# Starting each group's routed-expert stream from inside the block pipeline, with paced scatters and an earlier switch to the tail buffers

A Trainium2 kernel in Tile, reviewed for correctness before it was run.

## The reference

~~~python
import numpy as np
import jax
import jax.numpy as jnp
def _softmax(x, axis=-1):
    return jax.nn.softmax(x, axis=axis)
def _gelu(x):
    return jax.nn.gelu(x, approximate=True)
def _silu(x):
    return jax.nn.silu(x)
def _sigmoid(x):
    return jax.nn.sigmoid(x)
def _layernorm(x, axis=-1, eps=1e-05):
    m = jnp.mean(x, axis=axis, keepdims=True)
    v = jnp.var(x, axis=axis, keepdims=True)
    return (x - m) / jnp.sqrt(v + eps)
def _scatter_add(tgt, idx, src, axis=0):
    return tgt.at[idx].add(src)
def _segment_sum(src, seg, n):
    return jax.ops.segment_sum(src, seg, n)
kernel_name = 'mk_seq_preln_d1_jaxref_r4_e4cb5b'
def setup_inputs(seed: int=0):
    np.random.seed(seed)
    _w = jnp.asarray
    def _L0_attn_setup():
        import jax, jax.numpy as jnp
        import numpy as np
        LN_EPS = 1e-05
        WKV_EPS = 1e-08
        def _layernorm(x, g, b):
            mu = jnp.mean(x, axis=-1, keepdims=True)
            var = jnp.mean((x - mu) ** 2, axis=-1, keepdims=True)
            return (x - mu) * jax.lax.rsqrt(var + LN_EPS) * g + b
        def _time_mix(xn, Wr, Ww, Wk, Wv, Wo, time_decay):
            r = jax.nn.sigmoid(jnp.einsum('bsd,ed->bse', xn, Wr))
            w = -jnp.exp(jnp.einsum('bsd,ed->bse', xn, Ww))
            k = jnp.einsum('bsd,ed->bse', xn, Wk)
            v = jnp.einsum('bsd,ed->bse', xn, Wv)
            ewk = jnp.exp(w + k)
            decay = jnp.exp(time_decay)
            def step(carry, inp):
                num, den = carry
                e, vt = inp
                num = decay * num + e * vt
                den = decay * den + e
                wkv = num / (den + WKV_EPS)
                return ((num, den), wkv)
            B, S, D = xn.shape
            init = (jnp.zeros((B, D), xn.dtype), jnp.zeros((B, D), xn.dtype))
            (num_f, den_f), wkv = jax.lax.scan(step, init, (jnp.swapaxes(ewk, 0, 1), jnp.swapaxes(v, 0, 1)))
            wkv = jnp.swapaxes(wkv, 0, 1)
            out = jnp.einsum('bsd,ed->bse', r * wkv, Wo)
            final_state = jnp.stack([num_f, den_f], axis=1)
            return (out, final_state)
        def _channel_mix(xn, Wkey, Wval, Wrec):
            k = jnp.einsum('bsd,fd->bsf', xn, Wkey)
            k = jnp.square(jax.nn.relu(k))
            v = jnp.einsum('bsf,df->bsd', k, Wval)
            r = jax.nn.sigmoid(jnp.einsum('bsd,ed->bse', xn, Wrec))
            return r * v
        def _reference_tuple_inner(x, ln1_g, ln1_b, ln2_g, ln2_b, Wr, Ww, Wk, Wv, Wo, time_decay, time_first, Wkey, Wval, Wrec):
            tm, new_state = _time_mix(_layernorm(x, ln1_g, ln1_b), Wr, Ww, Wk, Wv, Wo, time_decay)
            x = x + tm
            x = x + _channel_mix(_layernorm(x, ln2_g, ln2_b), Wkey, Wval, Wrec)
            return (x, new_state)
        key = jax.random.key(seed)
        ks = jax.random.split(key, 16)
        B, S, D, F = (4, 512, 256, 1024)
        xavier_d = float(np.sqrt(6.0 / (D + D)))
        xavier_df = float(np.sqrt(6.0 / (D + F)))
        u = lambda k, sh, s: jax.random.uniform(k, sh, jnp.float32, -s, s)
        return {'x': jax.random.normal(ks[0], (B, S, D), jnp.float32), 'ln1_g': jnp.ones((D,), jnp.float32), 'ln1_b': jnp.zeros((D,), jnp.float32), 'ln2_g': jnp.ones((D,), jnp.float32), 'ln2_b': jnp.zeros((D,), jnp.float32), 'Wr': u(ks[1], (D, D), xavier_d), 'Ww': u(ks[2], (D, D), xavier_d), 'Wk': u(ks[3], (D, D), xavier_d), 'Wv': u(ks[4], (D, D), xavier_d), 'Wo': u(ks[5], (D, D), xavier_d), 'time_decay': jax.random.uniform(ks[6], (D,), jnp.float32, -1.0, 0.0), 'time_first': jax.random.uniform(ks[7], (D,), jnp.float32, -1.0, 1.0), 'Wkey': u(ks[8], (F, D), xavier_df), 'Wval': u(ks[9], (D, F), xavier_df), 'Wrec': u(ks[10], (D, D), xavier_d)}
    _L0_attn_in = _L0_attn_setup()
    def _L0_ffn_setup():
        import jax, jax.numpy as jnp
        import numpy as np
        DMODEL = 256
        N_EXPERTS = 32
        EXPERT_SIZE = 128
        N_HEADS = 4
        WEIGHT_SCALE = 1.0
        key = jax.random.key(seed)
        k0, k1, k2, k3 = jax.random.split(key, 4)
        x = jax.random.normal(k0, (2, 512, DMODEL), dtype=jnp.float32)
        expert_sel = jax.random.normal(k1, (N_EXPERTS, DMODEL), dtype=jnp.float32) * DMODEL ** (-0.5)
        keys = jax.random.normal(k2, (N_EXPERTS, DMODEL, EXPERT_SIZE), dtype=jnp.float32) * DMODEL ** (-0.5)
        values = jax.random.normal(k3, (N_EXPERTS, EXPERT_SIZE, DMODEL), dtype=jnp.float32) * (N_EXPERTS * EXPERT_SIZE) ** (-0.5)
        return {'x': x, 'expert_sel': expert_sel, 'keys': keys, 'values': values}
    _L0_ffn_in = _L0_ffn_setup()
    _d = {'L0_attn_x': _L0_attn_in['x'], 'L0_attn_ln1_g': _L0_attn_in['ln1_g'], 'L0_attn_ln1_b': _L0_attn_in['ln1_b'], 'L0_attn_ln2_g': _L0_attn_in['ln2_g'], 'L0_attn_ln2_b': _L0_attn_in['ln2_b'], 'L0_attn_Wr': _L0_attn_in['Wr'], 'L0_attn_Ww': _L0_attn_in['Ww'], 'L0_attn_Wk': _L0_attn_in['Wk'], 'L0_attn_Wv': _L0_attn_in['Wv'], 'L0_attn_Wo': _L0_attn_in['Wo'], 'L0_attn_time_decay': _L0_attn_in['time_decay'], 'L0_attn_time_first': _L0_attn_in['time_first'], 'L0_attn_Wkey': _L0_attn_in['Wkey'], 'L0_attn_Wval': _L0_attn_in['Wval'], 'L0_attn_Wrec': _L0_attn_in['Wrec'], 'L0_ffn_expert_sel': _L0_ffn_in['expert_sel'], 'L0_ffn_keys': _L0_ffn_in['keys'], 'L0_ffn_values': _L0_ffn_in['values']}
    _x0 = _d['L0_attn_x']
    _d['L0_attn_x'] = jax.random.normal(jax.random.fold_in(jax.random.key(seed), 1), (8, 1024, 256), dtype=_x0.dtype)
    del _x0
    return _d
def reference(L0_attn_x, L0_attn_ln1_g, L0_attn_ln1_b, L0_attn_ln2_g, L0_attn_ln2_b, L0_attn_Wr, L0_attn_Ww, L0_attn_Wk, L0_attn_Wv, L0_attn_Wo, L0_attn_time_decay, L0_attn_time_first, L0_attn_Wkey, L0_attn_Wval, L0_attn_Wrec, L0_ffn_expert_sel, L0_ffn_keys, L0_ffn_values):
    def _L0_attn_ref(x, ln1_g, ln1_b, ln2_g, ln2_b, Wr, Ww, Wk, Wv, Wo, time_decay, time_first, Wkey, Wval, Wrec):
        import jax, jax.numpy as jnp
        import numpy as np
        LN_EPS = 1e-05
        WKV_EPS = 1e-08
        def _layernorm(x, g, b):
            mu = jnp.mean(x, axis=-1, keepdims=True)
            var = jnp.mean((x - mu) ** 2, axis=-1, keepdims=True)
            return (x - mu) * jax.lax.rsqrt(var + LN_EPS) * g + b
        def _time_mix(xn, Wr, Ww, Wk, Wv, Wo, time_decay):
            r = jax.nn.sigmoid(jnp.einsum('bsd,ed->bse', xn, Wr))
            w = -jnp.exp(jnp.einsum('bsd,ed->bse', xn, Ww))
            k = jnp.einsum('bsd,ed->bse', xn, Wk)
            v = jnp.einsum('bsd,ed->bse', xn, Wv)
            ewk = jnp.exp(w + k)
            decay = jnp.exp(time_decay)
            def step(carry, inp):
                num, den = carry
                e, vt = inp
                num = decay * num + e * vt
                den = decay * den + e
                wkv = num / (den + WKV_EPS)
                return ((num, den), wkv)
            B, S, D = xn.shape
            init = (jnp.zeros((B, D), xn.dtype), jnp.zeros((B, D), xn.dtype))
            (num_f, den_f), wkv = jax.lax.scan(step, init, (jnp.swapaxes(ewk, 0, 1), jnp.swapaxes(v, 0, 1)))
            wkv = jnp.swapaxes(wkv, 0, 1)
            out = jnp.einsum('bsd,ed->bse', r * wkv, Wo)
            final_state = jnp.stack([num_f, den_f], axis=1)
            return (out, final_state)
        def _channel_mix(xn, Wkey, Wval, Wrec):
            k = jnp.einsum('bsd,fd->bsf', xn, Wkey)
            k = jnp.square(jax.nn.relu(k))
            v = jnp.einsum('bsf,df->bsd', k, Wval)
            r = jax.nn.sigmoid(jnp.einsum('bsd,ed->bse', xn, Wrec))
            return r * v
        def _reference_tuple_inner(x, ln1_g, ln1_b, ln2_g, ln2_b, Wr, Ww, Wk, Wv, Wo, time_decay, time_first, Wkey, Wval, Wrec):
            tm, new_state = _time_mix(_layernorm(x, ln1_g, ln1_b), Wr, Ww, Wk, Wv, Wo, time_decay)
            x = x + tm
            x = x + _channel_mix(_layernorm(x, ln2_g, ln2_b), Wkey, Wval, Wrec)
            return (x, new_state)
        return _reference_tuple_inner(x, ln1_g, ln1_b, ln2_g, ln2_b, Wr, Ww, Wk, Wv, Wo, time_decay, time_first, Wkey, Wval, Wrec)[0]
    def _L0_ffn_ref(x, expert_sel, keys, values):
        import jax, jax.numpy as jnp
        import numpy as np
        DMODEL = 256
        N_EXPERTS = 32
        EXPERT_SIZE = 128
        N_HEADS = 4
        WEIGHT_SCALE = 1.0
        B, S, D = x.shape
        xt = x.reshape(-1, D)
        N = xt.shape[0]
        sel_logits = jnp.einsum('nd,ed->ne', xt, expert_sel)
        gates = jax.nn.sigmoid(sel_logits)
        sel_val, sel_idx = jax.lax.top_k(gates, N_HEADS)
        gate_full = jnp.zeros_like(gates).at[jnp.arange(N)[:, None], sel_idx].set(sel_val)
        scores = jax.nn.relu(jnp.einsum('nd,edf->nef', xt, keys))
        scores = scores * gate_full[:, :, None]
        out = jnp.einsum('nef,efv->nv', scores, values)
        return out.reshape(B, S, -1)
    x = L0_attn_x
    x = x + _L0_attn_ref(_layernorm(x, axis=-1), L0_attn_ln1_g, L0_attn_ln1_b, L0_attn_ln2_g, L0_attn_ln2_b, L0_attn_Wr, L0_attn_Ww, L0_attn_Wk, L0_attn_Wv, L0_attn_Wo, L0_attn_time_decay, L0_attn_time_first, L0_attn_Wkey, L0_attn_Wval, L0_attn_Wrec)
    x = x + _L0_ffn_ref(_layernorm(x, axis=-1), L0_ffn_expert_sel, L0_ffn_keys, L0_ffn_values)
    return x
_drawn_inputs = setup_inputs
def setup_inputs(seed=0):
    import zlib
    import numpy as np
    out = dict(_drawn_inputs(seed))
    spreads = {'L0_attn_ln1_g': (1.0, 0.2),
     'L0_attn_ln1_b': (0.0, 0.1),
     'L0_attn_ln2_g': (1.0, 0.2),
     'L0_attn_ln2_b': (0.0, 0.288)}
    factors = {}
    for name, (base, spread) in spreads.items():
        noise = np.random.default_rng([zlib.crc32(name.encode()), seed]).standard_normal(out[name].shape)
        drawn = base * np.exp(spread * noise) if base else spread * noise
        out[name] = jnp.asarray(drawn.astype(out[name].dtype))
    for name, factor in factors.items():
        out[name] = (out[name] * factor).astype(out[name].dtype)
    return out
~~~

## The kernel before

This version passed the check below.

Parts that the change does not touch are left out, as marked.

~~~python
from contextlib import ExitStack
import concourse.bass as bass
import concourse.tile as tile
from concourse import mybir
from concourse._compat import with_exitstack
from concourse.masks import make_identity
F32 = mybir.dt.float32
BF16 = mybir.dt.bfloat16
U32 = mybir.dt.uint32
I32 = mybir.dt.int32
AF = mybir.ActivationFunctionType
ALU = mybir.AluOpType
AX = mybir.AxisListType
PSUM = bass.MemoryType.PSUM
DRAM = bass.MemoryType.DRAM
ET = mybir.EngineType
P = 128
EPS = 1e-5
WKV_EPS = 1e-8
TOP = 4
PAD = 4
TAGS = 8
NOWHERE = float(1 << 20)
RUN = 8
TS = 256
GROUPS = ((10, 6, 2.2, 4, 0.5), (5, 4, 1.6, 4, 0.7), (1, 2, 1.0, 2, 1.0))
# ... lines 27 to 38 left out
):
    nc = tc.nc
    B, S, D = x.shape
    F = w_key.shape[-1]
    NE = w_exp.shape[1]
    KC = D // P
    FC = F // P
    TB = 512
    NT = TB // P
    NB = S // TB
    SJ = TS // P
    DX = D + TAGS
    EW = KC * P + D
    const = ctx.enter_context(tc.tile_pool(name="const", bufs=1))
    keep = ctx.enter_context(tc.tile_pool(name="keep", bufs=1))
    p1 = ctx.enter_context(tc.tile_pool(name="p1", bufs=1))
    p2 = ctx.enter_context(tc.tile_pool(name="p2", bufs=2))
    p3 = ctx.enter_context(tc.tile_pool(name="p3", bufs=3))
    p4 = ctx.enter_context(tc.tile_pool(name="p4", bufs=4))
    p16 = ctx.enter_context(tc.tile_pool(name="p16", bufs=16))
    ps_a = ctx.enter_context(tc.tile_pool(name="ps_a", bufs=4, space=PSUM))
    ps_c = ctx.enter_context(tc.tile_pool(name="ps_c", bufs=4, space=PSUM))
    dram = ctx.enter_context(tc.tile_pool(name="dram", bufs=1, space=DRAM))
    blocks = [(b, n) for b in range(B) for n in range(NB)]
    groups, first = [], 0
    for size, *_ in GROUPS:
        groups.append(list(range(first, first + size)))
        first += size
    assert first == len(blocks)
    group_of = {i: g for g, members in enumerate(groups) for i in members}
    def load(i):
        b, n = blocks[i]
        xt = p3.tile([P, NT, D], F32, tag="x", name=f"x_{i}")
# ... lines 72 to 77 left out
    ident = const.tile([P, P], F32, name="ident")
    make_identity(nc, ident)
    nhalf = const.tile([P, NT], F32, name="nhalf")
    nc.gpsimd.memset(nhalf, -0.5)
    csb = const.tile([P, 5, KC], F32, name="csb")
    nc.scalar.dma_start(out=csb, in_=cols)
    att = const.tile([P, 6, KC, D], F32, name="att")
# ... lines 85 to 87 left out
    wkey = const.tile([P, KC, F], F32, name="wkey")
    nc.sync.dma_start(out=wkey, in_=w_key.rearrange("(c p) f -> p c f", p=P))
    wval = const.tile([P, FC, D], F32, name="wval")
    nc.sync.dma_start(out=wval, in_=w_val.rearrange("(c p) d -> p c d", p=P))
    wsel = const.tile([P, KC, NE], F32, name="wsel")
    nc.scalar.dma_start(out=wsel, in_=w_sel.rearrange("(c p) e -> p c e", p=P))
    wexp = const.tile([P, NE, EW], F32, name="wexp")
# ... lines 95 to 97 left out
    W_R, W_W, W_K, W_V, W_O, W_REC = range(6)
    edec = const.tile([P, KC], F32, name="edec")
    nc.scalar.activation(edec, csb[:, 4, :], AF.Exp)
    ones = const.tile([P, P], BF16, name="ones")
    nc.gpsimd.memset(ones, 1.0)
    before = const.tile([P, P], BF16, name="before")
# ... lines 104 to 107 left out
    for g, members in enumerate(groups):
        gt = len(members) * TB
        r = const.tile([P, NE], F32, name=f"region1_{g}")
        nc.gpsimd.iota(
# ... lines 112 to 114 left out
            channel_multiplier=0,
            allow_small_or_imprecise_dtypes=True,
        )
        region1.append(r)
        n_tiles.append(gt * TOP // TS + NE // 2)
        regions.append(NE * (gt + TS))
        xs.append(dram.tile([regions[g] + TS, DX], F32, name=f"xs_{g}"))
        ys.append(dram.tile([gt * TOP, D], F32, name=f"ys_{g}"))
    tile_no = const.tile([P, 1], F32, name="tile_no")
    nc.gpsimd.iota(
        tile_no, pattern=[[0, 1]], base=0, channel_multiplier=1, allow_small_or_imprecise_dtypes=True
    )
    place = const.tile([P, NT], F32, name="place")
    nc.gpsimd.iota(
# ... lines 129 to 131 left out
        channel_multiplier=TOP,
        allow_small_or_imprecise_dtypes=True,
    )
    acc_d = [dram.tile([TB, D], F32, name=f"acc_{i}") for i in range(len(blocks))]
# ... lines 136 to 139 left out
    def clear(g):
        zeros = p2.tile([P, DX], F32, tag="g", name=f"zeros_{g}")
# ... lines 142 to 145 left out
        for j in range(SJ):
            fills.append(
                nc.sync.dma_start(
                    out=front_rows[:, j * P : (j + 1) * P, :].rearrange("e p d -> p e d"),
                    in_=zeros[:, None, :].to_broadcast([P, NE, DX]),
                )
            )
            fills.append(
                nc.sync.dma_start(
                    out=xs[g][regions[g] + j * P : regions[g] + (j + 1) * P, :], in_=zeros
                )
            )
        for fill in fills:
            apart("scatter", g, fill)
    def moments(src, i, k):
        mv = p2.tile([P, NT, 2], F32, tag="mv", name=f"mv_{i}_{k}")
        for t in range(NT):
            st = p3.tile([P, 6], F32, tag="st", name=f"st_{i}_{k}_{t}")
# ... lines 164 to 166 left out
    def rsqrt(var, i, k):
        ve = p2.tile([P, NT], F32, tag="ve", name=f"ve_{i}_{k}")
        if i < 2 and k in "abc":
            nc.gpsimd.tensor_scalar(ve, var, EPS, None, ALU.add)
            rs = p2.tile([P, NT], F32, tag=f"rs_{k}", name=f"rs_{i}_{k}")
# ... lines 172 to 174 left out
        bits = p2.tile([P, NT], I32, tag="bits", name=f"bits_{i}_{k}")
        nc.vector.tensor_scalar(bits, ve.bitcast(I32), 1, None, ALU.logical_shift_right)
        rs = p2.tile([P, NT], F32, tag=f"rs_{k}", name=f"rs_{i}_{k}")
        nc.vector.tensor_scalar(rs.bitcast(I32), bits, -1.0, float(0x5F3759DF), ALU.mult, ALU.add)
        step = p2.tile([P, NT], F32, tag="step", name=f"step_{i}_{k}")
# ... lines 180 to 192 left out
    def transposed(src, c, i, k):
        ps = ps_a.tile([P, TB], F32, tag="a", name=f"tr_{i}_{k}_{c}")
# ... lines 195 to 197 left out
    def project(w, rhs, i, k):
        ps = ps_a.tile([P, TB], F32, tag="a", name=f"pj_{i}_{k}")
# ... lines 200 to 203 left out
    routed = {}
    stores = {g: [] for g in range(len(groups))}
    def norm_a(i):
        m = mine[i]
        xa = p2.tile([P, NT, D], F32, tag="xa", name=f"xa_{i}")
        mv, rs = norm(m["x"], xa, i, "a")
        vb = p2.tile([P, NT], F32, tag="vb", name=f"vb_{i}")
# ... lines 211 to 214 left out
    def norm_b(i):
        m = mine[i]
        xn = p2.tile([P, NT, D], F32, tag="xn", name=f"xn1_{i}")
# ... lines 218 to 222 left out
    def turn_b(i):
        m = mine[i]
        xT = p3.tile([P, KC, TB], F32, tag="xT", name=f"xT1_{i}")
# ... lines 226 to 231 left out
    def mix_wk(i, c):
        m = mine[i]
        if c == 0:
            m["rw"] = p1.tile([P, KC, TB], F32, tag="rw", name=f"rw_{i}")
            m["tail"] = p2.tile([P, 2, KC], F32, tag="tail", name=f"tail_{i}")
        es = slice(c * P, (c + 1) * P)
        ps = project(lambda k: att[:, W_W, k, es], m["xT1"], i, f"w{c}")
        ek = p2.tile([P, TB], F32, tag="ek", name=f"ek_{i}_{c}")
# ... lines 240 to 244 left out
    def mix_vr(i, c):
# ... lines 246 to 248 left out
        ev = p2.tile([P, TB], F32, tag="ev", name=f"ev_{i}_{c}")
# ... lines 250 to 253 left out
    def mix_scan(i, c):
        n = blocks[i][1]
        m = mine[i]
        ek, ev, rc, tail = m["ek", c], m["ev", c], m["rw"][:, c, :], m["tail"]
        last = mine[i - 1]["tail"] if n else None
        num0 = last[:, 0, c : c + 1] if n else 0.0
        den0 = last[:, 1, c : c + 1] if n else 0.0
        decay = edec[:, c : c + 1].to_broadcast([P, TB])
        nc.vector.tensor_tensor_scan(ek, decay, ek, den0, ALU.mult, ALU.add)
# ... lines 263 to 270 left out
    def mix_out(i):
        m = mine[i]
        rw = m["rw"]
        for h in range(NT // 2):
            ps = ps_a.tile([P, 2, D], F32, tag="a", name=f"tm_{i}_{h}")
# ... lines 276 to 287 left out
    def scale_shift(src, i, k):
        mv = moments(src, i, k)
        rs = rsqrt(mv[:, :, 1], i, k)
        nb = p2.tile([P, NT], F32, tag=f"nb_{k}", name=f"nb_{i}_{k}")
# ... lines 292 to 304 left out
    def apply_c(i):
        m = mine[i]
        m["xn2"] = p2.tile([P, NT, D], F32, tag="xn", name=f"xn2_{i}")
        apply(m["xa"], m["xn2"], *m["c"])
    def turn_c(i):
        m = mine[i]
        xT = p3.tile([P, KC, TB], F32, tag="xT", name=f"xT2_{i}")
# ... lines 312 to 317 left out
    def receptance(i):
# ... lines 319 to 321 left out
        for h in range(NT // 2):
            ps = ps_a.tile([P, 2, D], F32, tag="a", name=f"rec_{i}_{h}")
# ... lines 324 to 333 left out
            sg = p2.tile([P, 2, D], F32, tag="sg", name=f"sg_{i}_{h}")
            nc.scalar.activation(sg, ps, AF.Tanh, scale=0.5)
            m["sg"].append(sg)
        m["cm"] = [ps_c.tile([P, 2, D], F32, tag="c", name=f"cm_{i}_{h}") for h in range(NT // 2)]
    def keys_of(i, f):
        m = mine[i]
        ps = project(lambda k: wkey[:, k, f * P : (f + 1) * P], m["xT2"], i, f"f{f}")
        k2 = p3.tile([P, TB], F32, tag="k2", name=f"k2_{i}_{f}")
# ... lines 342 to 344 left out
    def values_of(i, f):
        m = mine[i]
        k2 = m.pop(("k2", f))
        for t in range(NT):
            nc.tensor.matmul(
                m["cm"][t // 2][:, t % 2, :],
                k2[:, t * P : (t + 1) * P],
                wval[:, f, :],
                start=(f == 0 and t % 2 == 0),
                stop=(f == FC - 1),
                skip_group_check=True,
            )
    def channel(i, f):
# ... lines 358 to 372 left out
    def apply_d(i):
        m = mine[i]
        m["x3"] = p2.tile([P, NT, DX], F32, tag="x3", name=f"x3_{i}")
        apply(m["x"], m["x3"], *m["d"])
    def turn_d(i):
        m = mine[i]
        xT = p3.tile([P, KC, TB], F32, tag="xT", name=f"xT3_{i}")
# ... lines 380 to 382 left out
    def gates_of(i):
        m = mine[i]
        xT = m["xT3"]
        ps = ps_a.tile([P, NT, NE], F32, tag="a", name=f"lg_{i}")
# ... lines 387 to 395 left out
        el = p1.tile([P, NT, NE], F32, tag="el", name=f"el_{i}")
        nc.scalar.activation(el, ps, AF.Exp, scale=-1.0)
        nc.vector.tensor_scalar(el, el, 1.0, None, ALU.add)
        ga = p2.tile([P, NT, NE + PAD], F32, tag="ga", name=f"ga_{i}")
        nc.vector.memset(ga[:, :, NE:], -1.0)
        nc.vector.reciprocal(ga[:, :, :NE], el)
        m8 = p2.tile([P, NT, 8], F32, tag="m8", name=f"m8_{i}")
        rp = p1.tile([P, NT, NE + PAD], F32, tag="rp", name=f"rp_{i}")
# ... lines 404 to 408 left out
        chosen = p2.tile([P, NT, NE], BF16, tag="chosen", name=f"chosen_{i}")
        nc.vector.tensor_tensor(chosen, ga[:, :, :NE], rp[:, :, :NE], ALU.not_equal)
        m["ga"], m["chosen"] = ga, chosen
    def rows_of(i):
# ... lines 413 to 415 left out
        ps = ps_a.tile([P, NT, NE], F32, tag="a", name=f"rank_{i}")
        prior = counted.get(g)
        nc.tensor.matmul(ps, before, chosen, start=True, stop=False, skip_group_check=True)
        for s in range(1, NT):
            nc.tensor.matmul(
# ... lines 421 to 423 left out
                start=False,
                stop=(s == NT - 1 and prior is None),
                skip_group_check=True,
            )
        total = p2.tile([P, NT, NE], BF16, tag="total", name=f"total_{i}")
        if prior is not None:
            nc.tensor.matmul(ps, ones, prior, start=False, stop=True, skip_group_check=True)
        key = p2.tile([P, NT, NE], F32, tag="key", name=f"key_{i}")
        nc.vector.tensor_tensor(key, ps, region1[g][:, None, :].to_broadcast([P, NT, NE]), ALU.add)
        nc.vector.tensor_tensor(key, key, chosen, ALU.mult)
        k8 = p2.tile([P, NT, 8], F32, tag="k8", name=f"k8_{i}")
        for t in range(NT):
            nc.vector.max(k8[:, t, :], key[:, t, :])
        tc.keep_in_program_order(
            nc.vector.tensor_scalar(
                m["x3"][:, :, D], place, float(groups[g].index(i) * TB * TOP), None, ALU.add
            )
        )
        nc.vector.tensor_copy(m["x3"][:, :, D + 1 :], k8[:, :, : TAGS - 1])
        row = p2.tile([P, NT, TOP], U32, tag="row", name=f"row_{i}")
        nc.vector.tensor_scalar(row, k8[:, :, :TOP], -1.0, None, ALU.add)
        chosen_sum = p2.tile([P, NE], F32, tag="csum", name=f"csum_{i}")
# ... lines 446 to 450 left out
        m["row"], m["key"], m["k8"] = row, key, k8
    waiting = []
    own_names = set()
    def scatter(i):
        waiting.extend((i, t, k) for t in range(NT) for k in range(TOP))
    def behind_others(s):
        own_names.add(s.ins.name)
        for other in reversed(nc.cur_bb.bb.instructions):
            if other.engine == ET.Pool and other.name not in own_names:
                tc.add_manual_dep(
# ... lines 461 to 465 left out
                return
    def post(count):
        for i, t, k in waiting[:count]:
            m = mine[i]
            g = group_of[i]
# ... lines 471 to 475 left out
            )
            apart("scatter", g, s)
            behind_others(s)
        del waiting[:count]
    def gates_by_row(i):
        m = mine[i]
        eq = p1.tile([P, NT, NE], F32, tag="eq", name=f"eq_{i}")
        gate = keep.tile([P, NT, TOP], F32, name=f"gate_{i}")
# ... lines 484 to 490 left out
    tables = {}
    blocks_over = []
    def tile_table(g):
        T = n_tiles[g]
        H = TS // 2
        assert T <= P
        scratch = p2.tile([P, NT * D], F32, tag="xn", name=f"scratch_{g}")
        taken = [0]
        def small(shape, name, dtype=F32):
            size = 1
            for n in shape:
                size *= n
            words = size // 2 if dtype == BF16 else size
            part = scratch[:, taken[0] : taken[0] + words]
            taken[0] += words
            part = part if dtype == F32 else part.bitcast(dtype)
            return part.rearrange("p (a b) -> p a b", a=shape[0]) if len(shape) == 2 else part
        ps = ps_a.tile([P, NE], F32, tag="a", name=f"count_{g}")
        nc.tensor.matmul(ps, ones, counted[g][:, 0, :], start=True, stop=True)
        up = small([NE], "up", I32)
        nc.vector.tensor_scalar(up, ps, float(H - 1), None, ALU.add)
# ... lines 512 to 576 left out
        yield
        stride = len(groups[g]) * TB + TS
        diag = small([2, P], "diag", BF16)
        ps = ps_a.tile([P, 2, P], F32, tag="a", name=f"all_{g}")
        for k in range(2):
            nc.vector.tensor_scalar(diag[:, k, :], ident, say[:, 0, k : k + 1], None, ALU.mult)
        nc.tensor.matmul(ps, ones, diag, start=True, stop=True)
        limit = p1.tile([P, 2, P], F32, tag="limit", name=f"limit_{g}")
        nc.vector.tensor_scalar(limit, ps, float(stride), float(stride + TS // 2), ALU.mult, ALU.add)
        ps = ps_a.tile([4, P], F32, tag="a", name=f"tr_say_{g}")
        nc.tensor.transpose(ps, say.rearrange("p a b -> p (a b)"), ident)
        table = keep.tile([4, P], I32, name=f"table_{g}")
        nc.vector.tensor_copy(table, ps)
        tables[g] = table, limit
    WHY = "made from counts that sum to the group's choices"
    def experts(g, pause):
        table, limit = tables[g]
        T = n_tiles[g]
        EXPERT, ROW = range(0, 4, 2)
# ... lines 596 to 598 left out
        def value(t, column, half, engine):
            start = t - t % RUN if t < whole_only else t - (t - whole_only) % RUN
            if (engine, start, column, half) not in ahead:
                stop = min(start + RUN, whole_only if t < whole_only else T)
                _, ahead[engine, start, column, half] = nc.values_load_multi_w_load_instructions(
                    table[column + half : column + half + 1, start:stop],
                    engines=[engine],
                    min_val=0,
                    max_val=most[column],
                    skip_runtime_bounds_check_because=WHY,
                )
            return ahead[engine, start, column, half][t - start]
        def parts(t):
            return [(0, 0, SJ)] if t < whole_only else [(j, j, j + 1) for j in range(SJ)]
        latest = {}
        def pinned(ins):
            before_it = latest.get(ins.ins.engine)
            if before_it is not None:
                tc.add_manual_dep(
                    ins.ins,
                    before_it,
                    mybir.DependencyInfo(mybir.DependencyClass.NoSync, mybir.DependencyReason.DATA),
                    reason="the tiles keep their order",
                )
            latest[ins.ins.engine] = ins.ins.name
            return ins
        def fetch(t):
            tag = "xT" if blocks_over and t % 2 else "xg"
            xg = p3.tile([P, SJ, DX], F32, tag=tag, name=f"xg_{g}_{t}")
            for half, j0, j1 in parts(t):
                at = value(t, ROW, half, ET.SP)
                n = j1 - j0
                source = xs[g][bass.ds(at, n * P), :].rearrange("(p j) d -> p j d", j=n)
                nc.sync.dma_start(out=xg[:, j0:j1, :], in_=source)
            return xg
        def places(t, xg):
            later = p2.tile([P, SJ, TOP], F32, tag="later", name=f"later_{g}_{t}")
            pinned(
                nc.vector.tensor_tensor(
                    later,
                    xg[:, :, D + 1 : D + 1 + TOP],
                    limit[:, :, t : t + 1].to_broadcast([P, SJ, TOP]),
                    ALU.is_gt,
                )
            )
            order = p2.tile([P, SJ], F32, tag="order", name=f"order_{g}_{t}")
            pinned(nc.vector.tensor_reduce(order, later, AX.X, ALU.add))
            to = p16.tile([P, SJ], U32, tag="to", name=f"to_{g}_{t}")
            pinned(nc.vector.tensor_tensor(to, order, xg[:, :, D], ALU.add))
            return to
        def keys(t):
            ks = []
            for half, _, _ in parts(t):
                e = value(t, EXPERT, half, ET.DVE)
                key = p4.tile([P, KC * P], F32, tag="key", name=f"key_{g}_{t}_{half}")
                pinned(nc.vector.tensor_copy(key, wexp[:, bass.ds(e, 1), : KC * P]))
                ks.append(key)
            return ks
        def turn(t, xg):
            ps = ps_a.tile([P, KC, TS], F32, tag="a", name=f"trx_{g}_{t}")
            for c in range(KC):
                for j in range(SJ):
                    last = pinned(
                        nc.tensor.transpose(
                            ps[:, c, j * P : (j + 1) * P], xg[:, j, c * P : (c + 1) * P], ident
                        )
                    )
            return ps, last
        def hidden(t, xgT, ks):
            ps = ps_a.tile([P, TS], F32, tag="a", name=f"ph_{g}_{t}")
            for key, (_, j0, j1) in zip(ks, parts(t)):
                cols = slice(j0 * P, j1 * P)
                for c in range(KC):
                    last = pinned(
                        nc.tensor.matmul(
                            ps[:, cols],
                            key[:, c * P : (c + 1) * P],
                            xgT[:, c, cols],
                            start=(c == 0),
                            stop=(c == KC - 1),
                        )
                    )
            return ps, last
        def result(t, hs):
            ps = ps_c.tile([P, SJ, D], F32, tag="c", name=f"po_{g}_{t}")
            for half, j0, j1 in parts(t):
                e = value(t, EXPERT, half, ET.PE)
                for j in range(j0, j1):
                    last = pinned(
                        nc.tensor.matmul(
                            ps[:, j, :],
                            hs[:, j * P : (j + 1) * P],
                            wexp[:, bass.ds(e, 1), KC * P :],
                            start=True,
                            stop=True,
                        )
                    )
            return ps, last
        def send(yg, to):
            for j in range(SJ):
                s = nc.gpsimd.indirect_dma_start(
                    out=ys[g],
                    out_offset=bass.IndirectOffsetOnAxis(ap=to[:, j : j + 1], axis=0),
                    in_=yg[:, j, :],
                    in_offset=None,
                    bounds_check=len(groups[g]) * TB * TOP - 1,
                    oob_is_err=False,
                )
                apart("store", g, s)
        def after(ins, pe):
            if pinned(ins) and pe is not None:
                tc.add_manual_dep(
                    ins.ins,
                    pe.ins.name,
                    mybir.DependencyInfo(mybir.DependencyClass.Sync, mybir.DependencyReason.DATA),
                    reason="one signal for three stages",
                )
        fetched, turned, made, ks, to = {}, {}, {}, {}, {}
        STAGE = 2
        coming = 0
        for step in range(T + 2 * STAGE):
            while coming < min(T, step + (5 if blocks_over else 3)):
                fetched[coming] = fetch(coming)
                coming += 1
            if step == 0:
                for _ in range(pause):
                    yield
            r, h = step - 2 * STAGE, step - STAGE
            signal = None
            if 0 <= r < T:
                po, signal = result(r, made.pop(r))
            if 0 <= h < T:
                ph, signal = hidden(h, turned.pop(h), ks.pop(h))
            if step < T:
                xg = fetched.pop(step)
                trx, signal = turn(step, xg)
            if step < T:
                xgT = turned[step] = p3.tile([P, KC, TS], F32, tag="xgT", name=f"xgT_{g}_{step}")
                move = nc.scalar.copy if g else nc.vector.tensor_copy
                after(move(xgT, trx), signal)
                to[step] = places(step, xg)
            if step < T:
                ks[step] = keys(step)
            if 0 <= h < T:
                hs = made[h] = p3.tile([P, TS], F32, tag="hs", name=f"hs_{g}_{h}")
                after(nc.scalar.activation(hs, ph, AF.Relu), signal)
            if 0 <= r < T:
                tag = "k2" if blocks_over and r % 2 else "yg"
                yg = p3.tile([P, SJ, D], F32, tag=tag, name=f"yg_{g}_{r}")
                after(nc.scalar.copy(yg, po), signal)
                send(yg, to.pop(r))
            yield
    def combine(g):
        parts = [(i, t) for i in groups[g] for t in range(NT)]
        got, sums = [], {}
        def begin(j):
            i, t = parts[j]
            if t == 0:
                sums[i] = p3.tile([P, NT, D], F32, tag="x", name=f"ac_{i}")
                nc.sync.dma_start(out=sums[i], in_=acc_d[i].rearrange("(t p) d -> p t d", p=P))
        def gather(j):
            i, t = parts[j]
            tags = ("g", "xn", "xa") if blocks_over else ("g",)
            g4 = p2.tile([P, TOP, D], F32, tag=tags[j % len(tags)], name=f"g_{i}_{t}")
            first = TOP * (groups[g].index(i) * TB + t * P)
            rows = ys[g][first : first + TOP * P, :].rearrange("(p k) d -> p k d", k=TOP)
            nc.sync.dma_start(out=g4, in_=rows)
            got.append((j, [g4[:, k, :] for k in range(TOP)]))
        def add():
            j, rows = got.pop(0)
            i, t = parts[j]
            ac = sums[i][:, t, :]
            for k, gk in enumerate(rows):
                nc.vector.scalar_tensor_tensor(
                    ac, gk, routed[i][:, t, k : k + 1], ac, ALU.mult, ALU.add
                )
            return j
        def end(j):
            i, t = parts[j]
            b, n = blocks[i]
            if i == total_blocks - 1:
                rows = out[b, n * TB + t * P : n * TB + (t + 1) * P, :]
                nc.sync.dma_start(out=rows, in_=sums[i][:, t, :])
            elif t == NT - 1:
                rows = out[b, n * TB : (n + 1) * TB, :].rearrange("(t p) d -> p t d", p=P)
                nc.sync.dma_start(out=rows, in_=sums[i])
        begin(0)
        yield
        added = []
        for j in range(len(parts)):
            if j + 1 < len(parts):
                begin(j + 1)
            gather(j)
            while len(got) > (5 if blocks_over else 1):
                added.append(add())
            while len(added) > 1:
                end(added.pop(0))
            yield
        while got or added:
            if got:
                added.append(add())
            if len(added) > 1 or not got:
                end(added.pop(0))
            yield
    total_blocks = len(blocks)
    background = []
    def advance():
        post(1)
        for entry in list(background):
            entry[1] += 1.0
            while entry[1] > 0.0:
                try:
                    entry[1] -= 1.0 / next(entry[0])
                except StopIteration:
                    background.remove(entry)
                    break
    def drain():
        while background:
            advance()
    def beside(stream):
        next(stream)
        background.append([stream, 0.0])
    def do(piece, i, *args):
        if 0 <= i < total_blocks:
            piece(i, *args)
    def period(i):
        do(norm_d, i - 1)
        if i:
            do(mix_wk, i + 1, 0)
        advance()
        do(turn_c, i)
        if i:
            do(mix_vr, i + 1, 0)
        advance()
        do(apply_d, i - 1)
        do(fetch_block, i + 2)
        do(receptance, i)
        advance()
        do(channel, i, 0)
        if i:
            do(mix_scan, i + 1, 0)
        advance()
        if i:
            do(mix_wk, i + 1, 1)
        do(turn_d, i - 1)
        do(norm_a, i + 2)
        advance()
        do(channel, i, 1)
        advance()
        if i:
            do(mix_vr, i + 1, 1)
        advance()
        do(channel, i, 2)
        do(mix_scan, i + 1, 1)
        advance()
        do(gates_of, i - 1)
        do(channel, i, 3)
        do(norm_b, i + 2)
        advance()
        do(channel, i, 4)
        advance()
        do(mix_out, i + 1)
        do(norm_c, i + 1)
        advance()
        do(channel, i, 5)
        do(rows_of, i - 1)
        do(scatter, i - 1)
        do(turn_b, i + 2)
        advance()
        do(channel, i, 6)
        advance()
        do(channel, i, 7)
        do(gates_by_row, i - 1)
        advance()
        do(apply_c, i + 1)
        do(channel_end, i)
        advance()
    STEPS = 16
    norm_a(0)
    norm_b(0)
    turn_b(0)
    mix_wk(0, 0)
    mix_vr(0, 0)
    norm_a(1)
    mix_wk(0, 1)
    mix_scan(0, 0)
    mix_vr(0, 1)
    norm_b(1)
    mix_scan(0, 1)
    turn_b(1)
    clear(0)
    mix_wk(1, 0)
    mix_vr(1, 0)
    mix_out(0)
    norm_c(0)
    mix_wk(1, 1)
    mix_vr(1, 1)
    apply_c(0)
    mix_scan(1, 0)
    done = set()
    def expert_group(g, wait, tiles, pause, sums):
        making = tile_table(g)
        next(making)
        for _ in range(wait):
            yield 1.0
        for _ in making:
            pass
        while g and ("tiles", g - 1) not in done:
            yield 1.0
        for _ in experts(g, 0 if g else 4):
            yield tiles
        done.add(("tiles", g))
        for _ in range(pause):
            yield 1.0
        while g and ("sums", g - 1) not in done:
            yield 1.0
        for _ in combine(g):
            yield sums
        done.add(("sums", g))
    for i in range(total_blocks + 1):
        for g, (size, *pace) in enumerate(GROUPS):
            if i == groups[g][-1] + 2:
                post(len(waiting))
                beside(expert_group(g, *pace))
        period(i)
        if i < 2:
            clear(i + 1)
        elif i < 6:
            load_experts(i - 2)
    blocks_over.append(True)
    post(len(waiting))
    beside(expert_group(len(groups) - 1, *GROUPS[-1][1:]))
    drain()
def kernel(
    L0_attn_x, L0_attn_ln1_g, L0_attn_ln1_b, L0_attn_ln2_g, L0_attn_ln2_b, L0_attn_Wr, L0_attn_Ww,
    L0_attn_Wk, L0_attn_Wv, L0_attn_Wo, L0_attn_time_decay, L0_attn_time_first, L0_attn_Wkey,
    L0_attn_Wval, L0_attn_Wrec, L0_ffn_expert_sel, L0_ffn_keys, L0_ffn_values,
):
    import numpy as np
    import concourse.bacc as bacc
    from concourse.bass_utils import run_bass_kernel_spmd
    a = np.asarray
    x = a(L0_attn_x)
    D = x.shape[-1]
    vectors = (L0_attn_ln1_g, L0_attn_ln1_b, L0_attn_ln2_g, L0_attn_ln2_b, L0_attn_time_decay)
    weights = (L0_attn_Wr, L0_attn_Ww, L0_attn_Wk, L0_attn_Wv, L0_attn_Wo, L0_attn_Wrec)
    keys = a(L0_ffn_keys)
    NE, _, ES = keys.shape
    given = {
        "x": x,
        "cols": np.stack([a(v) for v in vectors]).reshape(len(vectors), D // P, P).transpose(2, 0, 1),
        "w_att": np.stack([a(w).T for w in weights]),
        "w_key": a(L0_attn_Wkey).T,
        "w_val": a(L0_attn_Wval).T,
        "w_sel": a(L0_ffn_expert_sel).T,
        "w_exp": np.concatenate(
            [
                keys.reshape(NE, D // P, P, ES).transpose(2, 0, 1, 3).reshape(P, NE, -1),
                a(L0_ffn_values).transpose(1, 0, 2),
            ],
            axis=-1,
        ),
    }
    nc = bacc.Bacc("TRN2", target_bir_lowering=False, num_devices=1)
    arrays, args = {}, []
    for name, v in given.items():
        v = np.ascontiguousarray(v)
        arrays[f"in_{name}"] = v
        args.append(nc.dram_tensor(f"in_{name}", v.shape, mybir.dt.from_np(v.dtype), kind="ExternalInput").ap())
    args.append(nc.dram_tensor("out_0", x.shape, F32, kind="ExternalOutput").ap())
    with tile.TileContext(nc) as tc:
        rwkv_then_routed_experts(tc, *args)
    r = run_bass_kernel_spmd(nc, [arrays], core_ids=[0])
    return r.results[0]["out_0"]
~~~

## The change

The change starts a group's expert work as soon as its last block has been ranked, instead of waiting for a later block boundary. A new `route` step ranks the block, queues its scatters and launches `expert_group`. The full flush of queued scatters is replaced by a faster pace, four per `advance()`, when a group's last block is at the head of the queue. For the last blocks `route` runs slightly earlier, and the spare buffers behind `blocks_over` open before the final period, so that less work is left for the drain.

~~~diff
--- before.py
+++ after.py
@@ -802,9 +802,10 @@
             yield
     total_blocks = len(blocks)
     background = []
     def advance():
-        post(1)
+        last_of_group = waiting and waiting[0][0] in [members[-1] for members in groups]
+        post(4 if last_of_group else 1)
         for entry in list(background):
             entry[1] += 1.0
             while entry[1] > 0.0:
                 try:
@@ -820,8 +821,14 @@
         background.append([stream, 0.0])
     def do(piece, i, *args):
         if 0 <= i < total_blocks:
             piece(i, *args)
+    def route(i):
+        do(rows_of, i)
+        do(scatter, i)
+        for g, (_, *pace) in enumerate(GROUPS):
+            if i == groups[g][-1]:
+                beside(expert_group(g, *pace))
     def period(i):
         do(norm_d, i - 1)
         if i:
             do(mix_wk, i + 1, 0)
@@ -856,14 +863,16 @@
         do(norm_b, i + 2)
         advance()
         do(channel, i, 4)
         advance()
+        if i + 1 >= total_blocks:
+            route(i - 1)
         do(mix_out, i + 1)
         do(norm_c, i + 1)
         advance()
         do(channel, i, 5)
-        do(rows_of, i - 1)
-        do(scatter, i - 1)
+        if i + 1 < total_blocks:
+            route(i - 1)
         do(turn_b, i + 2)
         advance()
         do(channel, i, 6)
         advance()
@@ -915,20 +924,15 @@
         for _ in combine(g):
             yield sums
         done.add(("sums", g))
     for i in range(total_blocks + 1):
-        for g, (size, *pace) in enumerate(GROUPS):
-            if i == groups[g][-1] + 2:
-                post(len(waiting))
-                beside(expert_group(g, *pace))
+        if i == total_blocks:
+            blocks_over.append(True)
         period(i)
         if i < 2:
             clear(i + 1)
         elif i < 6:
             load_experts(i - 2)
-    blocks_over.append(True)
-    post(len(waiting))
-    beside(expert_group(len(groups) - 1, *GROUPS[-1][1:]))
     drain()
 def kernel(
     L0_attn_x, L0_attn_ln1_g, L0_attn_ln1_b, L0_attn_ln2_g, L0_attn_ln2_b, L0_attn_Wr, L0_attn_Ww,
     L0_attn_Wk, L0_attn_Wv, L0_attn_Wo, L0_attn_time_decay, L0_attn_time_first, L0_attn_Wkey,
~~~

## The check

The check is the build for the chip, then a run in the instruction-level simulator with its race detector on. The run must end, and the outputs must be finite and agree with the reference within bounds. The ways it can end:

A. it passes
B. a data race: two accesses to the same memory (SBUF, PSUM or DRAM) that nothing orders, a PSUM bank conflict among them
C. a semaphore race: a wait that different increments can meet, or an increment or clear that is not ordered with a wait and can change what the wait sees
D. deadlock or hang: instructions wait on each other for ever, whether the build finds the cycle, the simulator stops, or the run times out
E. NaN or inf turns up in an output or on the way
F. wrong values: finite, but they differ from the reference by more than the check allows
G. a read of memory that was never written or still holds another tile's data, or an access out of bounds
H. the build refuses the kernel: no space, an operand or instruction that the hardware rules do not allow, or a check of the builder such as low-precision accumulation
I. the chip stops the program with an error

## The review, before the run

**Order of scatters and fetches on `xs[g]` (least trusted).**
Scatters in `post` write `xs[g]`, and `fetch` reads it on the SP queue. Tile derives the order from program order, so a fetch waits only for scatters already emitted. A scatter emitted later becomes a write after that read. The old `post(len(waiting))` before `beside(expert_group(...))` put every scatter first. The new code relies on `post(4 if last_of_group else 1)` finishing within the `wait` steps.

The backlog decides this. `scatter` queues NT*TOP = 16 entries per block. `period` contains 15 calls of `advance()`, each posting one, so every block leaves one entry behind. When `route(9)` runs, 9 entries of block 8 are still queued ahead of block 9's 16.

`last_of_group` tests only `waiting[0][0]`, which is 8, so the pace stays at one. Counting advances k after `route(9)`:
- k=1..9 post block 8's remainder.
- k=10..13 post block 9, four at a time.

`expert_group(0)` has wait=6. Its first yield is spent in `beside`, and k=1..5 use the other five. At k=6 `making` finishes and `experts(0, 4)` starts. `fetch` 0, 1 and 2 are emitted before the `pause` yields, so the pause does not protect them. At 2.2 steps per advance, fetches 3..13 are emitted by k=12. At k=6, three scatters of block 8 and all 16 of block 9 have not been emitted.

Group 1 has the same shape. The tail `route(14)` comes one advance earlier, so 5 entries of block 13 precede block 14's 16. Posting lasts until k=9, but wait=4 starts the fetches at k=4. Group 2 is safe because it waits for `("tiles", 1)`.

**Do those fetches touch missing rows?**
Group 0 has 5120*4/32 = 640 rows per expert on average, apparently in rank order. Block 9 then holds roughly the last 64 ranks. Tiles 0..13 are whole 256-row tiles of the first few experts. The table code is hidden. However, any expert whose count rounds to an even number of 128-row halves has a whole tile reaching its last rank, and several of the first experts should.

`clear` fills only the front TS rows of each region and the tail, so missing rows are unwritten DRAM, which is NaN here. The NaN enters the transposes, the hidden products and `to`, which adds `xg[:, :, D]`. The true destination rows in `ys` are then never stored, and `combine` reads NaN there too. The dependencies are consistent, so the race detector has nothing to report.

**Deadlock over slots.**
- `x3_10` reuses `x3_8`, whose last scatters come at k=7..9. They wait for fetches 0..4, which need turns 0 and 1 and `places` 0 and 1. Both turns precede `turn_d(10)` in tag "a", so there is no cycle. The old version already had such late scatters for block 7.
- `scratch_0` in "xn" ends at k=6, before `norm_b(13)` needs the slot.
- `limit` has one buffer, and `limit_2` waits for group 1's last `places`. One "a" slot stays held and three remain, as before.
- "xT" in period 16: tiles 11 and 13 and `xT3_15` fill three slots. Fetch 15 waits for turn 11 and `places` 11, 17 for those of 13 and 19 for those of 15, so it proceeds.
- A `scratch_2` behind in-flight "xn" gathers waits for an add that does not depend on it.

**Tail buffers.**
An odd `xg` is 2112 bytes in a 4096-byte "xT" slot. `yg` matches "k2" at 2048 bytes, and `g4` matches "xn" and "xa" at 4096. No block work uses xn, xa or k2 for activations in period 16.

**Safe.**
`counted[g]` is updated in `rows_of` before `tile_table` reads it. `routed[i]` is set by `gates_by_row` long before `combine`. PSUM groups, dtypes and index arithmetic are unchanged.

Chances: A 8%, B 3%, C 1%, D 6%, E 60%, F 6%, G 14%, H 1%, I 1%.
Forecast: E.

## The result

The version produced NaN or inf.

~~~text
NonfiniteError: xs_0_119 has 19272 nan elements, 28.515625%
~~~

## The repair

A later version passed the same check. Against the failing version:

~~~diff
--- before.py
+++ after.py
@@ -906,18 +906,20 @@
     mix_scan(1, 0)
     done = set()
     def expert_group(g, wait, tiles, pause, sums):
         making = tile_table(g)
         next(making)
         for _ in range(wait):
             yield 1.0
         for _ in making:
             pass
+        while any(group_of[i] == g for i, _, _ in waiting):
+            yield 1.0
         while g and ("tiles", g - 1) not in done:
             yield 1.0
         for _ in experts(g, 0 if g else 4):
             yield tiles
         done.add(("tiles", g))
         for _ in range(pause):
             yield 1.0
         while g and ("sums", g - 1) not in done:
             yield 1.0
~~~

## Why

**The fault.** In program order, fetches from `xs[g]` come before scatters that write the same rows. The old loop ran `post(len(waiting))` directly before `beside(expert_group(g, *pace))`, so every queued scatter of the group was emitted before the stream that reads them. The change deletes that flush. `route` calls `scatter`, which only appends 16 entries to `waiting`, and then starts the stream. The paced `post(4 if last_of_group else 1)` has to empty the queue within the stream's `wait` steps, and it does not.

**The count for group 0.** `period` makes 15 calls of `advance()`. Each block queues NT*TOP = 16 entries and each call posts one, so one entry per block stays behind. At `route(9)`, 9 entries of block 8 are ahead of block 9's 16. The head of the queue is block 8 for nine calls, so the faster pace starts only at the tenth and the queue empties at the thirteenth.

With wait = 6, `beside` uses one yield and five calls use the rest. In the sixth call `experts` starts and emits fetches 0, 1 and 2, before its `pause` yields. At that point 3 + 16 = 19 entries are not emitted. Steps at 2.2 per call then emit fetches 3 to 13 by the twelfth call.

Tile orders what has been emitted. These fetches do not wait for scatters that come later; those become writes after the read. The rows are outside what `clear` zeroed, so nothing had written them when they were read, and the simulator fills such memory with NaN.

**The message.** The percentage gives 19272 / 0.28515625 = 67584 = 256 * 264, which is TS rows of DX elements: the source view of one whole-tile fetch. Dividing 19272 by 264 gives 73, a whole number, which fits 73 rows never written; a computed NaN would have spared the place number in column D. If each entry carries one choice for 128 tokens, 19 entries are 2432 rows, or 76 per expert over 32 experts. The 73 rows agree with that size.

**The repair.** `while any(group_of[i] == g for i, _, _ in waiting):` with `yield 1.0` holds the stream before `experts` until no entry of the group is queued. `advance()` posts before it steps the streams, so for group 0 the loop ends in the thirteenth call, after the last four scatters. Every fetch of a group then follows every scatter of that group in program order. `drain` also calls `advance()`, so the wait ends in the tail too. This is a cure: it restores the order that the flush gave, and the diff contains nothing else.

Group 1 had the same fault by count. At `route(14)` there are 5 entries of block 13 and 16 of block 14, posting lasts nine calls, and with wait = 4 fetches begin in the fourth. No run shows that failure separately; the same loop covers it.

The earlier `blocks_over.append(True)` and the choice between two places for `route` stay in the passing version. The early place gives group 1 one call less, but it is not the cause.

**Not settled.** The message does not say which tile or fetch it was: the average missing per expert is 76 at the sixth call, 68 at the eighth and 64 at the ninth, all near 73. The layout of tiles inside a region is in lines left out. The suffix 119 is not explained by anything printed.

## On a chip

Yes, by the code: the fetch would be issued before the scatters, so the missing rows would hold whatever HBM held there before. Unless that happened to be the right data, those tokens' expert results would be wrong or never stored, and a leftover place number within the `bounds_check` could also overwrite another row of `ys`. This rests on the code; no run on a chip is shown.

## The review in hindsight

The forecast was right in letter and cause. The deciding step was to count the queue against the stream's start: 9 entries of block 8 ahead of block 9's 16, `last_of_group` looking only at `waiting[0][0]`, and "At k=6, three scatters of block 8 and all 16 of block 9 have not been emitted." It also saw that "`fetch` 0, 1 and 2 are emitted before the `pause` yields, so the pause does not protect them", which rules out the pause as a protection.

The second deciding step was that `clear` covers only the front rows and the tail, so an early fetch meets rows never written rather than stale zeros. The review also explained why the race detector would have nothing to report: the order is consistent, only the wrong way round.

One step that the run does not confirm is the condition "any expert whose count rounds to an even number of 128-row halves has a whole tile reaching its last rank". It rests on a layout in lines left out. The message confirms a whole-tile read of 256 rows, but not that condition.

The review went on to trace NaN through the transposes, `to` and `ys`. The message names `xs_0` itself, so the failure was reported on the fetched rows and that later path was not shown.

## What to carry to other kernels

When a change replaces a flush with a paced queue, count the entries queued at the moment the reader starts, backlog from earlier items included, against the steps the reader waits. Tile orders accesses as the code emits them, so a read emitted before its producer does not wait for it and the race detector may stay silent. Gate the reader on its own entries having all been queued and the queue being empty of them, not on a number of steps. When a NaN report gives a count and a percentage, divide them: the size of the view and the number of whole rows can identify the access.
